# A change to a kernel

A Trainium2 kernel in raw Bass for eight cores. Each change is traced through the code before it is run; then its result is given, and at the end why.

## The inputs

The reference program's inputs, by name, type and shape, before any split over the cores:

~~~text
L0_attn_hidden_states: float32 [8, 2048, 1024]
L0_attn_Wq: float32 [256, 1024]
L0_attn_Wk: float32 [256, 1024]
L0_attn_Wv: float32 [1024, 1024]
L0_attn_Wo: float32 [1024, 1024]
L0_attn_g_weight: float32 [64]
L0_ffn_W1: float32 [4096, 1024]
L0_ffn_b1: float32 [4096]
L0_ffn_W2: float32 [1024, 4096]
L0_ffn_b2: float32 [1024]
~~~

## The kernel

This version passes the check below. Parts that the changes do not touch are left out, as marked.

~~~python
import contextlib
import math
import numpy as np
import concourse.bass as bass
import concourse.mybir as mybir
from concourse.bass_utils import run_bass_kernel_spmd
F32 = mybir.dt.float32
BF16 = mybir.dt.bfloat16
AF = mybir.ActivationFunctionType
ALU = mybir.AluOpType
AX = mybir.AxisListType.X
T = 2048
D = 1024
E = 64
FF = 4096
NT = 16
KD = 8
NI = 32
NJ = 32
SC = 1.0 / math.sqrt(32.0)
BI = 4.0 / math.sqrt(32.0)
KB = 1024
# ... lines 23 to 29 stand in the diff
LN_LATE = {0: 4, 2: 7, 4: 10}
def turned_first(i):
    t = ln_tile(i - 1) if i else None
    return () if t is None else (t,)
def turned_late(i):
    return (LN_LATE[i],) if i in LN_LATE else ()
# ... lines 36 to 39 left out
def side_unit(i):
    B, ph = i // 4, i % 4
# ... lines 42 to 48 left out
    elif B == 4 and ph in (0, 2):
        return (("vv", 24), None, ("qv", B + 1))[ph]
    elif B < 7 and ph in (1, 2):
# ... lines 52 to 55 left out
def value_unit(n):
    if not 16 <= n < 28:
        return own_unit(n)
    m, r = divmod(n - 16, 4)
    return (("vv", n), ("vv", n - 1), ("qv", (2, 3, 5)[m]), ("v1", n))[r]
# ... lines 61 to 81 stand in the diff
            order += [("th", 0)]
    return order + [("wo", 29), ("wo", 30), ("wo", 31)]
UNITS = unit_table()
UID = {u: n for n, u in enumerate(UNITS)}
A_DONE = []
D_DONE = []
for _kind, _n in UNITS:
# ... lines 89 to 95 stand in the diff
LAST_ON_PAIR = [max([m for m in range(n) if PAIR_NO[m] == PAIR_NO[n]], default=None)
                for n in range(len(UNITS))]
LOADS = [("a1", n) for n in range(16)] + [("t1", n) for n in range(12)]
LOADS += [("t2", 0), ("t1", 12), ("t2", 1), ("t1", 13), ("t2", 2), ("t1", 14),
          ("t2", 3), ("t1", 15)]
LOADS += [("t2", n) for n in range(4, 16)]
LID = {x: n for n, x in enumerate(LOADS)}
STG = [n % 2 for n in range(28)] + [None] * (len(LOADS) - 28)
# ... lines 104 to 108 left out
GP_Q = {3: 1, 6: 2, 10: 3, 14: 4, 18: 5, 22: 6, 26: 7}
GP_LOADS = {8: [0, 1], 25: [16], 26: [17], 30: [18]}
for _n in range(2, 16):
    GP_LOADS[9 + _n] = GP_LOADS.get(9 + _n, []) + [_n]
GP_LOADS[25] = [16]
# ... lines 114 to 121 stand in the diff
NG = 2 * NU
PRODUCTS = ("P1", "P7", "P5", "P6", "P2", "P4", "P3")
def up_order():
    order = []
    for g in range(NG):
        for name in PRODUCTS:
            if name not in ("P7", "P4"):
                order.append((g, name))
            elif g >= 2:
                order.append((g - 1, name))
        if g == 0:
            order += [(0, "P7"), (0, "P4")]
    return order + [(NG - 1, "P7"), (NG - 1, "P4")]
# ... lines 135 to 150 left out
COPY_NO = {n: k + 1 for k, n in enumerate(COPIED)}
def out_no(q, name):
    return 4 * q + [x[0] for x in OUT[4 * q:4 * q + 4]].index(name)
LAST_OF = {"C11": "P2", "C22": "P7", "C12": "P3", "C21": "P4"}
ROW_SUM_AT = {21: "T1", 23: "T2", 25: "T4", 27: "T3"}
SIGN_AT = {22: 0, 24: 1, 26: 2, 28: 3, 29: 4, 30: 5, 31: 6}
def build_program():
# ... lines 158 to 161 left out
    wo_d = nc.dram_tensor("wo", [KD, 2, 128, 512], F32, kind="ExternalInput").ap()
    g_d = nc.dram_tensor("g128", [128, 1], F32, kind="ExternalInput").ap()
    w1_d = nc.dram_tensor("w1r", [16, 4, 128, 512], F32, kind="ExternalInput").ap()
    b1_d = nc.dram_tensor("b1r", [128, 32], F32, kind="ExternalInput").ap()
    w2_d = nc.dram_tensor("w2r", [16, 4, 128, 512], F32, kind="ExternalInput").ap()
# ... lines 167 to 169 left out
    def at(name, shape, dt, off_kb):
        return nc.alloc_sbuf_tensor_at(name, shape, dt,
                                       offset=SBUF_BASE + int(off_kb * KB))
# ... lines 173 to 206 left out
    xn_tm = at("xn_tm", [128, 2, D], BF16, 200)
    ident = at("ident", [128, 128], BF16, 196.25)
# ... lines 209 to 211 left out
    wo = at("wo_sb", [128, KD, D], BF16, 100)
    yT = at("yT", [128, NT, KD, 128], BF16, 116)
# ... lines 214 to 217 left out
    kf0 = at("kf0", [128, 2, 8, 8, 16], BF16, 172)
    kf1 = at("kf1", [128, 2, 2, 128], BF16, 176)
    qf0 = at("qf0", [128, 2, 8, 128], BF16, 177)
    Am = at("Am", [128, 2, 8, 128], BF16, 181)
    qf1 = at("qf1", [128, 2, 2, 512], BF16, 185)
# ... lines 223 to 229 stand in the diff
    tril05 = at("tril05", [128, 128], BF16, 197.75)
    tio = at("tio", [128, 8, 16], F32, 198)
    Ix = at("Ix", [128, 8, 25], BF16, 198.5)
    Bh = at("Bh", [128, 8], F32, 199)
    mio = at("mio", [128, 2, 4], F32, 199.25)
    mtmp = at("mtmp", [128, 4], F32, 199.5)
    m1 = at("m1", [128, 2, 4], F32, 199.75)
    C_G, C_EPS, C_BI, C_Z, C_O, C_J = 0, 1, 2, 3, 4, 12
# ... lines 238 to 241 left out
    C_MV = 104
    C_SD = 108
    C_RC = 110
    C_SS = 112
    C_SR = 128
    C_RI = 144
    C_ONES = 256
    def cc(col, n=1):
        return consts[:, col:col + n]
# ... lines 251 to 253 left out
    pST = nc.alloc_psum_tensor("pST", [128, 1024], F32)
    pY = nc.alloc_psum_tensor("pY", [128, 1024], F32)
# ... lines 256 to 272 left out
    def bank(key, half=0):
        t = (pSS, pW, pY)[PAIR_NO[UID[key]]]
        return t[:, 512 * half:512 * half + 512]
    def banks(key):
        return (pSS, pW, pY)[PAIR_NO[UID[key]]][:]
    ctx = contextlib.ExitStack()
    def S(name):
        return ctx.enter_context(nc.semaphore(name))
    class Ring:
        def __init__(self, name, k):
            self.s = [S(f"{name}{n}") for n in range(k)]
# ... lines 284 to 286 left out
            e.wait_ge(*ring_done(self, i))
    dC = S("dC"); dB2 = S("dB2"); dX = Ring("dX", 4); dA2 = Ring("dA2", 3)
    dQK = [S("dQK0"), S("dQK1")]; dV0 = [S("dV0a"), S("dV0b")]; dV1 = [S("dV1a"), S("dV1b")]; dWO = S("dWO")
    dQS = S("dQS"); dQP = S("dQP"); dQR = S("dQR"); dLD = Ring("dLD", 3)
# ... lines 291 to 304 stand in the diff
    dC12 = S("dC12"); dC22 = S("dC22"); sTS = S("sTS")
    sWA = S("sWA"); sWS = S("sWS"); sTW = S("sTW"); sTWA = S("sTWA"); sHA = S("sHA")
    sH = {"S1": S("sH1"), "S2": S("sH2"), "S3": S("sH3"), "S4": S("sH4")}
    dHS = [S("dHS0"), S("dHS1")]; dHL = Ring("dHL", 16)
    class Waits:
# ... lines 310 to 318 left out
        def ahead(self, *pairs):
            left = self.unmet(pairs)
            for s, v in left[:-1]:
                self.wait_ge(s, v)
            return left[-1] if left else None
        def on(self, ins, pair):
            if pair is not None and self.unmet([pair]):
                ins._wait_ge(*pair)
                self.met[pair[0].name] = pair[1]
            return ins
# ... lines 329 to 331 left out
    def filled(key):
        return pWU, UID[key] + 1
    def emptied(key):
        pairs = []
        if "A" in EMPTIED_BY[key[0]]:
            pairs.append((aW, A_DONE[UID[key]]))
        if "D" in EMPTIED_BY[key[0]]:
            pairs.append((dW, D_DONE[UID[key]]))
        return pairs
    def left_by(key):
        m = LAST_ON_PAIR[UID[key]]
        return [] if m is None else emptied(UNITS[m])
# ... lines 344 to 351 left out
    def unit_filled(e, key):
        e.wait_ge(*filled(key))
# ... lines 354 to 359 left out
    def product(e, g, name):
        e.wait_ge(pP, UP_NO[(g, name)])
    def down_product(e, q, name):
        e.wait_ge(pD, DOWN_NO[(q, name)])
# ... lines 364 to 371 left out
    def turned(e, t):
        if t < T_PE:
            e.wait_ge(aT, t + 1)
# ... lines 375 to 377 left out
    def values(n):
        return v2[:, n - 16, :] if 16 <= n < 28 else vk[:, n % 2, 0:512]
# ... lines 380 to 384 left out
    def sync_stream(e):
# ... lines 386 to 388 left out
        def x_next(t):
            e.wait_ge(sXN, t + 1)
# ... lines 391 to 398 left out
        e.dma_start(out=cc(C_G), in_=g_d).then_inc(dC, 16)
# ... lines 400 to 451 left out
    def gp_stream(e):
# ... lines 453 to 464 left out
        e.memset(qf1[:].rearrange("p a g t -> p (a g t)"), 1.0).then_inc(sMS, 1)
# ... lines 466 to 475 left out
        def wo_in(n):
# ... lines 477 to 480 left out
            ).then_inc(dWO, 16)
        def load(n):
            kind, u = LOADS[n]
            before = [m for m in range(n) if STG[m] == STG[n]]
            if before:
                was, wu = LOADS[before[-1]]
                if was == "a1" and wu in A1_DVE:
                    e.wait_ge(sA1D, A1_DVE.index(wu) + 1)
                elif was == "a1":
                    e.wait_ge(sA1, A1_ACT.index(wu) + 1)
# ... lines 491 to 496 left out
            src = w1_d[u] if kind in ("a1", "t1") else w2_d[u]
            e.dma_start(out=stg[STG[n]][:].rearrange("p (m f) -> p m f", m=4, f=512),
                        in_=src.rearrange("m p f -> p m f")).then_inc(dL[STG[n]], 16)
        for i in range(NI):
# ... lines 501 to 514 left out
            if i == 10:
                e.dma_start(out=b2bc[:], in_=b2_d.broadcast_to([128, D])).then_inc(dB2, 16)
# ... lines 517 to 542 left out
    def vec_stream(e):
        w = Waits(e)
        su = [0]
        def pub(ins):
            su[0] += 1
            ins.then_inc(sSU, 1)
        def fence():
            e.wait_ge(sSU, su[0])
        def ln_a(t):
            s6 = C_ST + 12 * (t % 2)
            w.on(e.bn_stats(cc(s6, 6), xr[:, t % 4, 0:512]),
                 ring_done(dX, t)).then_inc(sLB, 1)
            e.bn_stats(cc(s6 + 6, 6), xr[:, t % 4, 512:1024]).then_inc(sLB, 1)
# ... lines 556 to 569 stand in the diff
        pub(e.memset(cc(C_EPS), 1e-5))
        pub(e.memset(cc(C_BI), BI))
        pub(e.memset(cc(C_Z), 0.0))
        pub(e.memset(cc(C_O), 1.0))
        pub(e.memset(consts[:, C_ONES:C_ONES + 128], 1.0))
        e.wait_ge(sIO, 2)
        t2 = tio[:].rearrange("p a b -> p (a b)")
        pub(e.tensor_single_scalar(ident[:], t2, 0.0, ALU.is_equal))
        pub(e.tensor_single_scalar(Ix[:, :, 0:16], tio[:], 0.0, ALU.is_equal))
        pub(e.tensor_single_scalar(Ix[:, :, 16:25], tio[:, :, 0:9], 0.0,
                                   ALU.is_equal))
        pub(e.tensor_single_scalar(htmp[:], hio[:], 0.0, ALU.is_ge))
        fence()
        pub(e.scalar_tensor_tensor(hmask[:], hio[:], 15.0, htmp[:], ALU.is_le,
                                   ALU.mult))
        pub(e.tensor_reduce(Bh[:], Ix[:, :, 0:16], AX, ALU.add))
# ... lines 586 to 610 left out
        pub(e.tensor_scalar(mtmp[0:32], mio[0:32, 0, :], 0.0, 1.0 / 32, ALU.is_ge,
                            ALU.mult))
        pub(e.tensor_scalar(mtmp[32:64], mio[32:64, 0, :], 32.0, 1.0 / 32, ALU.is_ge,
                            ALU.mult))
        pub(e.tensor_scalar(mtmp[64:128], mio[64:128, 1, :], 0.0, 0.25, ALU.is_ge,
                            ALU.mult))
        fence()
        pub(e.scalar_tensor_tensor(m1[0:32, 0, :], mio[0:32, 0, :], 7.0, mtmp[0:32],
                                   ALU.is_le, ALU.mult))
        pub(e.scalar_tensor_tensor(m1[32:64, 1, :], mio[32:64, 0, :], 39.0,
                                   mtmp[32:64], ALU.is_le, ALU.mult))
        pub(e.scalar_tensor_tensor(
            m1[64:128, :, :], mio[64:128, 1, :].unsqueeze(1).broadcast_to([64, 2, 4]),
            15.0, mtmp[64:128].unsqueeze(1).broadcast_to([64, 2, 4]), ALU.is_le,
            ALU.mult))
# ... lines 626 to 631 stand in the diff
                 filled((kind, 0))).then_inc(dW, 1)
        def empty_qk(B):
            w.on(e.tensor_copy(qkT[:, B % 2, :, :].rearrange("p a t -> p (a t)"),
                               banks(("qk", B))), filled(("qk", B))).then_inc(dW, 1)
        def empty_kx(n):
            key = own_unit(n)
            if key[0] == "vk":
                w.on(e.tensor_copy(vk[:, n % 2, 512:1024], bank(key, 1)),
                     filled(key)).then_inc(dW, 1)
        def empty_v(B):
            w.on(e.tensor_copy(values(side_value(B)), bank(("qv", B), 1)),
                 filled(("qv", B))).then_inc(dW, 1)
        def features_k(i):
            b = i % 2
            key = own_unit(i)
            p = (dW, D_DONE[UID[key]]) if key[0] == "vk" else emptied(key)[0]
# ... lines 648 to 651 left out
            e.tensor_tensor(
# ... lines 653 to 655 left out
                ALU.mult)
            e.tensor_tensor(
# ... lines 658 to 660 left out
                ALU.mult)
            o1 = kf1[:, b, :, :]
            q1 = list(o1.ap[0])
            e.tensor_tensor(
                bass.AP(o1.tensor, o1.offset, [q1, [160, 2], [8, 4], [1, 8]]),
                bass.AP(k16.tensor, k16.offset, [p0, [256, 2], [64, 4], [1, 8]]),
                bass.AP(k16.tensor, k16.offset + 8, [p0, [256, 2], [64, 4], [1, 8]]),
                ALU.mult)
            e.tensor_copy(
# ... lines 670 to 690 stand in the diff
            p = w.ahead(*sent, filled(("wo", i)))
            w.on(e.tensor_tensor(rst[:, c % 3, :], banks(("wo", i)), b2bc[:],
                                 ALU.add), p).then_inc(dW, 1)
        def abs_sum(key, col):
            w.on(e.tensor_reduce(cc(col), stg[STG[LID[key]]][:], AX, ALU.add,
                                 apply_absolute_value=True), loaded(key)).then_inc(sA1D, 1)
        def sum_part(i):
            if i in A1_SLOT and A1_SLOT.index(i) in A1_DVE:
                n = A1_SLOT.index(i)
                abs_sum(("a1", n), C_A1 + n)
        def abs_sum2(n):
            w.on(e.tensor_reduce(cc(C_A2 + n), stg2[n % 3][:], AX, ALU.add,
                                 apply_absolute_value=True),
                 ring_done(dA2, n)).then_inc(sA2[1], 1)
        def threshold(src, n, col):
            e.tensor_scalar(cc(C_TH), src, 1.0 / (FF * D), 1e-8, ALU.mult,
                            ALU.max).then_inc(sTH, 1)
            e.wait_ge(sTH, n + 1)
            e.tensor_scalar(cc(col), cc(C_TH), 0.5, None, ALU.mult).then_inc(sTC, 1)
            e.tensor_scalar(cc(col + 1), cc(C_TH), -0.5, None,
                            ALU.mult).then_inc(sTC, 1)
            e.wait_ge(sTC, 2 * n + 2)
        tern = [0]
        def ternary(dst, key, col, done, part=slice(0, 2048)):
            src = stg[STG[LID[key]]][:, part]
            dst = dst[:, part]
# ... lines 717 to 719 left out
            last = w.on(e.scalar_tensor_tensor(dst, src, cc(col), dst, ALU.is_gt,
# ... lines 721 to 742 left out
        def ternary2(u):
            p = w.ahead(loaded(("t2", u)), (sSG, u + 1))
            dst = wr[u][:].rearrange("p j f -> p (j f)")
# ... lines 746 to 765 left out
        def add12(g):
            p = w.ahead((aU2, g + 1), made(g, "P3"))
            b = up_bank(g, "C12")
            w.on(e.tensor_tensor(b, b, u2[:, g % 2, :], ALU.add), p).then_inc(dC12, 1)
        def add22(g):
# ... lines 771 to 773 left out
            w.on(e.tensor_tensor(up_bank(g, "C22"), up_bank(g, "C21"), s5[:, g % 2, :],
                                 ALU.add), p).then_inc(dC22, 1)
        empty_first("q", 0)
        p, = emptied(("q", 0))
        for h in range(8):
            w.on(e.tensor_scalar(qblk[:, 0, h, :], qkT[:, 0, 0, :], hmask[:, h:h + 1],
                                 None, ALU.mult), p).then_inc(dQM, 1)
# ... lines 781 to 783 left out
        for i in range(NI):
            B = i // 4
            b = i % 2
            if i in LN_LATE:
                ln_b(LN_LATE[i])
            if i == 0:
                empty_kx(0)
# ... lines 791 to 798 stand in the diff
                w.on(e.tensor_tensor(
                    st1[:].rearrange("p g (j f) -> p g j f", j=4, f=E),
                    pST[:, 512:1024].rearrange("p (g j f) -> p g j f", g=2, j=4, f=E),
                    m1[:].unsqueeze(3).broadcast_to([128, 2, 4, E]),
# ... lines 803 to 829 stand in the diff
                e.wait_ge(sA1, len(A1_ACT))
                e.wait_ge(sA1D, len(A1_DVE))
                e.tensor_reduce(cc(C_S1), cc(C_A1, 16), AX, ALU.add).then_inc(sTR, 1)
            if i == TH_SLOT:
                unit_filled(w, ("th", 0))
                e.tensor_copy(cc(C_S1), bank(("th", 0))[:, 0:1]).then_inc(dW, 1)
                unit_emptied(w, ("th", 0))
                threshold(cc(C_S1), 0, C_T1)
            if i in (28, 29):
# ... lines 839 to 845 stand in the diff
        add22(0)
        empty_wo(29)
        ternary1(1)
        empty_wo(30)
        empty_wo(31)
        sums1(1)
        for g in range(2, NG):
# ... lines 853 to 860 left out
            elif 4 <= g <= 28 and g % 2 == 0:
# ... lines 862 to 864 left out
            if g == 20:
                e.wait_ge(sA2[0], 8)
                e.wait_ge(sA2[1], 8)
                e.tensor_reduce(cc(C_S2), cc(C_A2, 16), AX, ALU.add).then_inc(sTR, 1)
            if g == 21:
                e.wait_ge(pTH, 1)
# ... lines 871 to 891 left out
        def own_sum(ins):
            hs[0] += 1
            ins.then_inc(sHA, 1)
        def sums_h(q, name):
# ... lines 896 to 902 left out
            for jh in range(2):
# ... lines 904 to 906 left out
                if name == "S1":
                    ins = e.tensor_tensor(s1, a21, a22, ALU.add)
                elif name == "S2":
                    ins = e.tensor_tensor(s2, s1, a11, ALU.subtract)
                elif name == "S3":
                    ins = e.tensor_tensor(a21, a11, a21, ALU.subtract)
                else:
                    ins = e.tensor_tensor(s4, a12, s2, ALU.subtract)
# ... lines 915 to 928 left out
        def out_part(n):
# ... lines 930 to 932 left out
            if n in COPY_NO:
                full = [(aE, COPY_NO[n])]
            else:
                full = [ring_done(dO, n - 4), down_made(q, name if q < 2 else LAST_OF[name])]
            src = r if n in COPY_NO else down_bank(
                q, "C21" if q >= 2 and name == "C22" else name)
            if q >= 2 and name in ("C22", "C12"):
                kept, done, no = ((ds5, aD5, 1) if name == "C22" else (du2, aDU, 2))
                p = w.ahead((done, q - 1), *full)
                w.on(e.tensor_tensor(r, src, kept[:], ALU.add), p).then_inc(dRU, 1)
                full = [(dRU, 2 * (q - 2) + no)]
                src = r
            p = w.ahead(ring_done(dLD, n), *full)
            w.on(e.tensor_tensor(r, src, ld[n % 3][:], ALU.add), p).then_inc(dOE, 1)
# ... lines 947 to 952 left out
        for q in range(2, 8):
            more = q + 1 < 8
            if more:
# ... lines 956 to 960 left out
            out_part(4 * q + 2)
            if more:
                sums_h(q + 1, "S4")
            out_part(4 * q + 3)
# ... lines 965 to 974 stand in the diff
                ins = e.copy(vk[:, n % 2, 0:512], bank(key))
            else:
                ins = e.copy(vk[:, n % 2, 512:1024], bank(key))
            w.on(ins, filled(key)).then_inc(aW, 1)
        def empty_turned(t):
            w.on(e.copy(xnT[:, t, :, :].rearrange("p k f -> p (k f)"),
                        banks(("t", t))), filled(("t", t))).then_inc(aW, 1)
        def features_q(n):
            w.on(e.activation(qf0[:, n % 2, :, :].rearrange("p h f -> p (h f)"),
                              banks(("q2", n)), AF.Square),
                 filled(("q2", n))).then_inc(aW, 1)
        def empty_side(key):
            kind, n = key
            p = filled(key)
            if kind == "vv":
                ins = w.on(e.copy(v2[:, n - 16:n - 14, :].rearrange("p c f -> p (c f)"),
                                  banks(key)), p)
            elif kind == "v1":
                ins = w.on(e.copy(v2[:, n - 16, :], bank(key)), p)
            else:
                w.on(e.activation(qf1[0:32, n % 2, 0, :], bank(key)[0:32, :],
                                  AF.Square), p)
# ... lines 997 to 1006 stand in the diff
                 loaded(key)).then_inc(done, 1)
        def sum_part(i):
# ... lines 1009 to 1025 stand in the diff
        w.wait_ge(dC, 32)
        empty_side(("qg", 0))
        for i in range(NI):
            b = i % 2
            w.on(e.activation(Am[:, b, :, :].rearrange("p h f -> p (h f)"),
# ... lines 1031 to 1060 stand in the diff
                sum_part(i)
            if side_unit(i) is not None and side_unit(i)[0] != "qk":
                empty_side(side_unit(i))
        def seed(g):
            free = []
            if g == 2:
                free = emptied(("wo", 30))
            elif g:
                free = [(aG, 2 * set_before(g) + 2)]
            p = w.ahead(*free, made(g, "P1"))
            w.on(e.copy(up_bank(g, "C21"), up_bank(g, "C11")), p).then_inc(aSD, 1)
        def keep5(g):
            p = w.ahead(*([(dC22, g - 1)] if g >= 2 else []), made(g, "P5"))
            w.on(e.copy(s5[:, g % 2, :], up_bank(g, "C12")), p).then_inc(aS5, 1)
        def keep_u2(g):
            p = w.ahead(*([(dC12, g - 1)] if g >= 2 else []), made(g, "P6"))
            w.on(e.copy(u2[:, g % 2, :], up_bank(g, "C21")), p).then_inc(aU2, 1)
        def gelu(g, par):
            u, p = g // 2, g % 2
            j = 2 * u + par
            free = [(dHS[par], 16 * u)] if p and u else []
            full = [(dC22, g + 1), made(g, "P4")] if par else [(dC12, g + 1)]
            q = w.ahead(*free, *full)
            if p:
                dst = hst[:, par, :].rearrange("p (k h t) -> p h k t", k=4, h=2, t=128)
            else:
                dst = hP[j // 16][:, :, j % 16, :, :].rearrange("p k h t -> p h k t")
            w.on(e.activation(dst, set_of(g)[par][:].rearrange("p (h k t) -> p h k t",
                                                               h=2, k=4, t=128),
                              AF.Gelu, bias=cc(C_B1 + j)), q).then_inc(aG, 1)
# ... lines 1091 to 1094 left out
        def sign2(u):
# ... lines 1096 to 1111 left out
            w.on(e.activation(wr[u][:].rearrange("p j f -> p (j f)"),
                              stg[STG[LID[("t2", u)]]][:], AF.Sign,
                              bias=cc(C_T2)), loaded(("t2", u))).then_inc(sSG, 1)
# ... lines 1115 to 1119 left out
        def copy_out(n):
            q = n // 4
            name = OUT[n][0]
            p = w.ahead(ring_done(dO, n - 4) if n >= 4 else (sT2, 16),
                        down_made(q, name if q < 2 else LAST_OF[name]))
            src = "C21" if q >= 2 and name == "C22" else name
# ... lines 1126 to 1135 stand in the diff
        keep5(1)
        keep_u2(1)
        for g in range(2, NG):
            seed(g)
            spill(g - 2, 1)
# ... lines 1141 to 1157 left out
        for q in range(2, 8):
# ... lines 1159 to 1165 left out
            w.on(e.copy(ds5[:], down_bank(q, "C12")), down_made(q, "P5")).then_inc(aD5, 1)
            if q > 2:
                evicted(w, q - 1, "C12")
            w.on(e.copy(du2[:], down_bank(q, "C21")), down_made(q, "P6")).then_inc(aDU, 1)
# ... lines 1170 to 1172 left out
    def ten_stream(e):
        w = Waits(e)
        def proj_q_or_k(dst, B, o, p=None):
            hf, t0 = B // 4, 4 * (B % 4)
            for kd in range(KD):
                mm = w.on(e.matmul(dst, wqk[:, hf, kd, o:o + 128],
# ... lines 1179 to 1181 left out
        def proj_v(dst, n, free=()):
            hf, c = n // 16, n % 16
            p = w.ahead(*((sem, 16) for sem in (dV0, dV1)[hf]), turned_pair(c), *free)
            for kd in range(KD):
                mm = w.on(e.matmul(dst, xnT[:, c, kd, :], wv[:, hf, kd, :],
                                   start=(kd == 0), stop=(kd == KD - 1)), p)
            return mm
        def own(n):
            key = own_unit(n)
            B, c4 = n // 4, n % 4
            free = left_by(key)
            if key[0] != "kx":
                mm = proj_v(bank(key), n, free)
            if key[0] != "v":
                p = w.ahead(*emptied(("qk" if B else "k", B)), *free)
                mm = w.on(e.matmul(bank(key, 1 if key[0] == "vk" else 0),
                                   qkT[:, B % 2, 1, 128 * c4:128 * c4 + 128],
                                   KX[:].rearrange("p h f -> p (h f)"),
                                   start=True, stop=True), p)
            mm.then_inc(pWU, 1)
        def spread_q(n):
            key = ("q2", n)
            B, c4 = n // 4, n % 4
            p = w.ahead(*emptied(("qk" if B else "q", B)), *left_by(key))
            for h in range(8):
                mm = w.on(e.matmul(banks(key)[:, 128 * h:128 * h + 128],
                                   L0[:, h, :, :].rearrange("p o i -> p (o i)"),
                                   qkT[:, B % 2, 0, 128 * c4:128 * c4 + 128],
                                   start=True, stop=True), p)
            mm.then_inc(pWU, 1)
        def turn(dst, t, free=()):
            p = w.ahead((sXN, t + 1), *free)
            for kd in range(KD):
                mm = w.on(e.matmul(dst[:, 128 * kd:128 * kd + 128],
# ... lines 1216 to 1227 stand in the diff
            p = w.ahead((dQK[0], 16), turned_pair(3))
            proj_q_or_k(bank((kind, 0)), 0, o, p).then_inc(pWU, 1)
        def side(key):
            kind, n = key
            free = left_by(key)
            if kind == "qk":
                p = w.ahead((dQK[n // 4], 16), turned_pair(4 * (n % 4) + 3), *free)
                proj_q_or_k(bank(key, 0), n, 0, p)
                mm = proj_q_or_k(bank(key, 1), n, 128)
            elif kind == "vv":
                proj_v(bank(key, 0), n, free)
                mm = proj_v(bank(key, 1), n + 1)
            elif kind == "v1":
                mm = proj_v(bank(key), n, free)
            else:
                p = w.ahead(*emptied(("qk" if n else "q", n)), *free)
                mm = w.on(e.matmul(bank(key)[0:64, :], L1[:].rearrange("p h i -> p (h i)"),
                                   qkT[:, n % 2, 0, :], start=True, stop=True), p)
                if kind == "qv":
                    mm = proj_v(bank(key, 1), side_value(n))
            mm.then_inc(pWU, 1)
        def scores(i):
            B, c4 = i // 4, i % 4
            key = ("s", i)
            ready = []
            if c4 == 0 and B == 0:
                ready = [(dQM, 8), *emptied(("k", 0))]
            elif c4 == 0:
                ready = [*emptied(("qk", B)), (dQS, 16 * (8 - Q_SHARE) * B),
                         (dQP, 16 * Q_SHARE * B)]
            p = w.ahead(*ready, *left_by(key))
            for n in range(2):
                mm = w.on(e.matmul(bank(key, n),
                                   qkT[:, B % 2, 1, 128 * c4:128 * c4 + 128],
                                   qblk[:, B % 2, 4 * n:4 * n + 4,
# ... lines 1263 to 1296 stand in the diff
            b = i % 2
            first = i % 16 == 0
            for h in range(8):
                w.on(e.matmul(pST[:, E * h:E * h + E],
                              kf0[:, b, h, :, :].rearrange("p o i -> p (o i)"),
                              values(i)[:, E * h:E * h + E], start=(first and h == 0),
                              stop=True, skip_group_check=True), (dKF, updates(i)))
            for g in range(2):
                mm = e.matmul(pST[:, 512 + 256 * g:768 + 256 * g], kf1[:, b, g, :],
                              values(i)[:, 256 * g:256 * g + 256],
                              start=(first and g == 0), stop=True,
                              skip_group_check=True)
            mm.then_inc(pU, 1)
        def proj_out(i):
# ... lines 1311 to 1317 stand in the diff
                                       wo[:, k, 512 * dh:512 * dh + 512],
                                       start=(k == 0), stop=(k == KD - 1)), p)
            mm.then_inc(pWU, 1)
        w.wait_ge(sSU, N_FIRST)
        for t in range(T_PE):
            turn(TURN[t][:], t).then_inc(pT, 1)
# ... lines 1324 to 1326 left out
        for i in range(NI):
            more = i + 1 < NI
            scores(i)
            if i == 0:
                own(0)
                own(1)
                w.wait_ge(sSU, N_SETUP)
            y_before(i)
            for t in turned_first(i):
                turn_unit(t)
# ... lines 1337 to 1358 stand in the diff
            if i == TH_SLOT:
                p = w.ahead(*left_by(("th", 0)), (sTR, 1))
                w.on(e.matmul(bank(("th", 0))[:, 0:1], consts[:, C_ONES:C_ONES + 128],
                              cc(C_S1), start=True, stop=True), p).then_inc(pWU, 1)
        def up(g, name):
            u, p = g // 2, g % 2
            m = set_before(g)
            waits = []
# ... lines 1367 to 1373 stand in the diff
                    waits += [(aG, 2 * m + 1)]
            elif name == "P5":
                waits = [(sWS, u + 1)]
                if g < 2:
                    waits += [(sTS, 4 * g + 4)]
            elif name == "P4":
                waits = [(dC22, g + 1)]
            elif name == "P6":
                waits = [(aSD, g + 1)]
            elif name == "P3":
                waits = [(aS5, g + 1)]
            elif name == "P7":
                waits = [(aU2, g + 1)]
            elif name == "P2" and g == 21:
                w.wait_ge(aG, 2 * m + 2)
                w.wait_ge(sTR, 2)
                e.matmul(up_bank(g, "C22")[:, 0:1], consts[:, C_ONES:C_ONES + 128],
                         cc(C_S2), start=True, stop=True).then_inc(pTH, 1)
            dst = up_bank(g, {"P1": "C11", "P2": "C11", "P5": "C12", "P3": "C12",
# ... lines 1393 to 1395 left out
            last = w.ahead(*waits)
            for kd in range(4):
# ... lines 1398 to 1401 left out
                elif name == "P3":
                    rows = xnT[:, b, 4 + kd, :]
                elif name == "P7":
# ... lines 1405 to 1407 left out
                mm = w.on(e.matmul(dst, w1c[u % 3][:, blk, 128 * kd:128 * kd + 128], rows,
                                   start=(kd == 0 and name in ("P1", "P5")),
                                   stop=(kd == 3), skip_group_check=True), last)
            mm.then_inc(pP, 1)
        for g in range(NG):
            for name in PRODUCTS:
                if name not in ("P7", "P4"):
                    up(g, name)
                elif g >= 2:
# ... lines 1417 to 1423 stand in the diff
                proj_out(31)
        up(NG - 1, "P7")
        def plain(q, u):
            last = w.ahead((sT2, u + 1),
                           *([(aG, 2 * NG - 2 + 2 * q)] if u == 0 else []))
            for par in range(2):
                for half in range(2):
                    for dh in range(2):
                        name = (("C11", "C12"), ("C21", "C22"))[half][dh]
                        mm = w.on(e.matmul(down_bank(q, name), h_part(q, u, par, half),
# ... lines 1434 to 1436 left out
                                           skip_group_check=True), last)
                        if u == NU - 1 and par == 1:
                            mm.then_inc(pD, 1)
            if q == 1 and u < NU - 1:
                mm.then_inc(pDU, 1)
# ... lines 1442 to 1447 left out
        def down(q, name):
# ... lines 1449 to 1467 left out
            dst = down_bank(q, {"P1": "C11", "P2": "C11", "P5": "C12", "P3": "C12",
                                "P6": "C21", "P7": "C21", "P4": "C21"}[name])
            for u in range(NU):
# ... lines 1471 to 1475 left out
                cols = {"P1": wr[u][:, 0, :], "P2": wr[u][:, 2, :], "P3": wr[u][:, 3, :],
# ... lines 1477 to 1482 left out
                mm = w.on(e.matmul(dst, rows, cols,
                                   start=(u == 0 and name in ("P1", "P5")),
                                   stop=(u == NU - 1), skip_group_check=True), p)
            mm.then_inc(pD, 1)
# ... lines 1487 to 1497 left out
def kernel(L0_attn_hidden_states, L0_attn_Wq, L0_attn_Wk, L0_attn_Wv,
# ... lines 1499 to 1509 left out
    wo = packed(f32(L0_attn_Wo).T.reshape(KD, 128, 2, 512).transpose(0, 2, 1, 3))
# ... lines 1511 to 1526 left out
~~~

## The check

Each version is built for the chip and then run in the instruction-level simulator with its race detector on. The run must end, and the outputs must be finite and agree with the reference within bounds. A version can fail by a data race, a semaphore race, a deadlock, NaN or inf, wrong values, a read of memory that it has not written, or a refusal by the build. The simulator fills memory that was never written with NaN and refuses most reads of bytes that still belong to an earlier tile.

## Change 1, to the kernel above

~~~diff
--- before.py
+++ after.py
@@ -23,7 +23,7 @@
 SBUF_BASE = 16512
 EMPTIED_BY = {"q": "D", "k": "D", "qk": "D", "qg": "A", "qv": "AD", "s": "A",
               "vk": "AD", "v": "A", "kx": "A", "q2": "A", "vv": "A", "v1": "A", "t": "A",
-              "wo": "D", "th": "D"}
+              "wo": "D", "th": "D", "r": "A"}
 TH_SLOT = 26
 def ln_tile(i):
     return {0: 5, 1: 6, 2: 8, 3: 9}.get(i, i + 7 if i <= 8 else None)
@@ -61,21 +61,27 @@
 def square_unit(B):
     return ("qv" if B in (2, 3, 5) else "qg", B)
 N_FIRST = 17
-N_SETUP = 26
+N_SETUP = 29
 def unit_table():
     order = [("q", 0), ("k", 0), ("qg", 0)]
     for i in range(NI):
         order += [("s", i)]
+        if 16 <= i < 31:
+            order += [("r", i - 1)]
         if i == 0:
             order += [("vk", 0)]
         order += [("t", t) for t in turned_first(i)]
         if i + 1 < NI:
             order += [own_unit(i + 1)]
+            if 1 <= i < 16:
+                order += [("r", i - 1)]
             if (i + 1) % 16:
                 order += [("q2", i + 1)]
         order += [("t", t) for t in turned_late(i)]
         if i >= 19:
             order += [("wo", i - 3)]
+        if i == 31:
+            order += [("r", 30)]
         if side_unit(i) is not None:
             order += [side_unit(i)]
         if i == TH_SLOT:
@@ -89,7 +95,7 @@
     A_DONE.append((A_DONE[-1] if A_DONE else 0) + ("A" in EMPTIED_BY[_kind]))
     D_DONE.append((D_DONE[-1] if D_DONE else 0) + ("D" in EMPTIED_BY[_kind]))
 PAIR_NO = [(n - UID[("s", 31)]) % 2 for n in range(len(UNITS))]
-assert PAIR_NO[UID[("wo", 28)]] == 1
+assert PAIR_NO[UID[("wo", 28)]] == 1 and PAIR_NO[UID[("r", 30)]] == 0
 PAIR_NO[UID[("wo", 29)]] = 1
 PAIR_NO[UID[("wo", 30)]] = 2
 PAIR_NO[UID[("wo", 31)]] = 1
@@ -114,8 +120,8 @@
 GP_LOADS[26] = [17]
 T_PE = 4
 A1_SLOT = list(range(10, 26))
-A1_DVE = list(range(6)) + list(range(6, 16, 2))
-A1_ACT = list(range(7, 16, 2))
+A1_DVE = list(range(11)) + [12, 14]
+A1_ACT = [11, 13, 15]
 def updates(i):
     return i + 1 if i < 15 else i
 NU = 16
@@ -223,7 +229,8 @@
     st0 = at("st0", [128, 512], BF16, 189)
     st1 = at("st1", [128, 2, 256], BF16, 190)
     ysq = at("ysq", [128, 512], BF16, 191)
-    ytm = at("ytm", [128, 2, 512], BF16, 192)
+    rb = at("rb", [128, 512], F32, 192)
+    eb = at("eb", [128, 128], BF16, 197.5)
     L0 = at("L0", [128, 8, 8, 16], BF16, 194)
     L1 = at("L1", [128, 8, 8], BF16, 196)
     KX = at("KX", [128, 8, 64], BF16, 196.5)
@@ -291,14 +298,14 @@
     dRS = Ring("dRS", 3); dO = Ring("dO", 4);
     dL = [S(f"dL{n}") for n in range(6)]
     sIO = S("sIO"); gMK = S("gMK"); sMS = S("sMS"); sSU = S("sSU")
-    sLB = S("sLB"); sLA = S("sLA"); sLS = S("sLS"); sLR = S("sLR"); sXN = S("sXN")
+    sLB = S("sLB"); sLA = S("sLA"); sLS = S("sLS"); sLN = S("sLN"); sXN = S("sXN")
     pWU = S("pWU"); pYD = S("pYD"); pU = S("pU")
-    pYT = S("pYT"); pTH = S("pTH"); pT = S("pT"); pP = S("pP"); pD = S("pD"); pDU = S("pDU")
-    aT = S("aT"); aYT = S("aYT"); aW = S("aW"); aYS = S("aYS"); aRS = S("aRS"); aS0 = S("aS0")
+    pTH = S("pTH"); pT = S("pT"); pP = S("pP"); pD = S("pD"); pDU = S("pDU")
+    aT = S("aT"); aW = S("aW"); aYS = S("aYS"); aLN = S("aLN"); aRS = S("aRS"); aS0 = S("aS0")
     sA1 = S("sA1"); sA1D = S("sA1D"); sA2 = [S("sA2a"), S("sA2d")]; sSG = S("sSG"); sRW = S("sRW"); aG = S("aG")
     aSD = S("aSD"); aS5 = S("aS5"); aU2 = S("aU2")
     aDS = S("aDS"); aE = S("aE"); aD5 = S("aD5"); aDU = S("aDU")
-    dQM = S("dQM"); dW = S("dW"); dKF = S("dKF"); dRD = S("dRD"); dRC = S("dRC")
+    dQM = S("dQM"); dW = S("dW"); dKF = S("dKF"); pR = S("pR")
     dNM = S("dNM"); dS1 = S("dS1"); sTR = S("sTR"); sTH = S("sTH"); sTC = S("sTC")
     sT1 = S("sT1"); sT2 = S("sT2"); sTA = S("sTA")
     dRB = S("dRB");  dOE = S("dOE"); dRU = S("dRU")
@@ -556,14 +563,12 @@
             w.on(e.bn_aggr(cc(C_MV + 2 * (t % 2), 2), cc(s6, 12)),
                  (sLB, 2 * t + 2)).then_inc(sLA, 1)
         def ln_b(t):
-            w.on(e.reciprocal(cc(C_RC + t % 2), cc(C_SD + t % 2)),
-                 (sLS, t + 1)).then_inc(sLR, 1)
             free = []
             if t >= T_PE + 2:
                 free = [filled(("t", t - 2))]
             elif t >= 2:
                 free = [(pT, t - 1)]
-            p = w.ahead(*free, (sLR, t + 1))
+            p = w.ahead(*free, (sLS, t + 1))
             w.on(e.tensor_scalar(xn_tm[:, t % 2, :], xr[:, t % 4, :],
                                  cc(C_MV + 2 * (t % 2)), cc(C_RC + t % 2),
                                  ALU.subtract, ALU.mult), p).then_inc(sXN, 1)
@@ -626,6 +631,10 @@
         pub(e.memset(m1[32:33, 0, :], 1.0))
         pub(e.memset(m1[0:1, 1, :], 1.0))
         pub(e.tensor_scalar(tril05[:], t2, 0.0, 0.5, ALU.is_ge, ALU.mult))
+        pub(e.memset(eb[:], 0.0))
+        fence()
+        pub(e.memset(eb[0:64, 0:64], 1.0 / E))
+        pub(e.memset(eb[64:128, 64:128], 1.0 / E))
         assert su[0] == N_SETUP
         def empty_first(kind, half):
             w.on(e.tensor_copy(qkT[:, 0, half, :], bank((kind, 0))),
@@ -670,21 +679,12 @@
                 bass.AP(o1.tensor, o1.offset + 64, [q1, [128, 2], [16, 4], [1, 16]]),
                 bass.AP(k16.tensor, k16.offset, [p0, [256, 2], [64, 4], [1, 16]])
             ).then_inc(dKF, 1)
-        def rms_and_scale(i):
-            b = i % 2
-            ri = cc(C_RI + 8 * b, 8)
-            w.on(e.reciprocal(ri, cc(C_SR + 8 * b, 8)), (aRS, i + 1)).then_inc(dRC, 1)
-            turned_out = [(pYT, i - 1)] if i >= 2 else []
-            p = w.ahead(*turned_out, (dRC, i + 1))
-            w.on(e.tensor_tensor(
-                ytm[:, b, :].rearrange("p (h f) -> p h f", h=8, f=E),
-                pY[:, 512 * b:512 * b + 512].rearrange("p (h f) -> p h f", h=8, f=E),
-                ri.unsqueeze(2).broadcast_to([128, 8, E]), ALU.mult), p).then_inc(dNM, 1)
-        def square_sums(i):
-            b = i % 2
-            w.on(e.tensor_reduce(cc(C_SS + 8 * b, 8),
-                                 ysq[:].rearrange("p (h f) -> p h f", h=8, f=E),
-                                 AX, ALU.add), (aYS, i + 1)).then_inc(dRD, 1)
+        def scale_y(i):
+            w.on(e.scalar_tensor_tensor(
+                yT[:, i % 16, 4 * (i // 16):4 * (i // 16) + 4, :].rearrange(
+                    "p b t -> p (b t)"),
+                pY[:, 512 * (i % 2):512 * (i % 2) + 512], cc(C_G), rb[:],
+                ALU.mult, ALU.mult), (aRS, i + 1)).then_inc(dNM, 1)
         def empty_wo(i):
             c = i - 16
             sent = [ring_done(dRS, c - 3)] if c >= 3 else [(dB2, 16)]
@@ -791,8 +791,6 @@
                 features_k(0)
             if ln_tile(i) is not None:
                 ln_a(ln_tile(i))
-            if 1 <= i < 19:
-                rms_and_scale(i - 1)
             if i + 1 < NI:
                 empty_kx(i + 1)
             if i % 16 < 15:
@@ -803,27 +801,22 @@
                     ALU.mult), (pU, updates(i))).then_inc(dS1, 1)
             if (i + 1) % 16 < 15 and i + 1 < NI:
                 features_k(i + 1)
+            if i:
+                scale_y(i - 1)
             if ln_tile(i) is not None:
                 ln_b(ln_tile(i))
             if i < 19:
-                if i >= 13:
-                    sum_part(i)
-                square_sums(i)
                 if side_unit(i) is not None and side_unit(i)[0] == "qk":
                     empty_qk(B + 1)
                 if side_unit(i) is not None and side_unit(i)[0] == "qv":
                     empty_v(B + 1)
-                if i < 13:
-                    sum_part(i)
             else:
-                rms_and_scale(i - 1)
-                sum_part(i)
                 if i in ROW_SUM_AT:
                     row_sum(ROW_SUM_AT[i], 0)
                 empty_wo(i - 3)
-                square_sums(i)
                 if side_unit(i) is not None and side_unit(i)[0] == "qk":
                     empty_qk(B + 1)
+            sum_part(i)
             if i + 1 in LN_LATE:
                 ln_a(LN_LATE[i + 1])
             if i == TH_SLOT - 1:
@@ -839,7 +832,7 @@
                 ternary1(0, slice(1024 * (i - 28), 1024 * (i - 27)))
             if i == 30:
                 sums1(0)
-        rms_and_scale(31)
+        scale_y(31)
         for name in ("T1", "T2", "T4", "T3"):
             row_sum(name, 1)
         add12(0)
@@ -965,10 +958,12 @@
     def sca_stream(e):
         w = Waits(e)
         w.wait_ge(sSU, 4)
-        e.activation(cc(C_J), cc(C_Z), AF.Sqrt)
-        def ln_sqrt(t):
-            w.on(e.activation(cc(C_SD + t % 2), cc(C_MV + 2 * (t % 2) + 1), AF.Sqrt,
-                              bias=cc(C_EPS)), (sLA, t + 1)).then_inc(sLS, 1)
+        e.activation(cc(C_J), cc(C_O), AF.Ln)
+        def ln_root(t):
+            w.on(e.activation(cc(C_SD + t % 2), cc(C_MV + 2 * (t % 2) + 1), AF.Ln,
+                              bias=cc(C_EPS)), (sLA, t + 1)).then_inc(sLN, 1)
+            w.on(e.activation(cc(C_RC + t % 2), cc(C_SD + t % 2), AF.Exp, scale=-0.5),
+                 (sLN, t + 1)).then_inc(sLS, 1)
         def empty_own(n):
             key = own_unit(n)
             if key[0] in ("vk", "v"):
@@ -997,10 +992,16 @@
                 ins = e.activation(qf1[32:64, n % 2, 1, :], bank(key)[32:64, :],
                                    AF.Square)
             ins.then_inc(aW, 1)
-        def rms_sqrt(i):
-            w.on(e.activation(cc(C_SR + 8 * (i % 2), 8), cc(C_SS + 8 * (i % 2), 8),
-                              AF.Sqrt, scale=1.0 / E, bias=cc(C_EPS)),
-                 (dRD, i + 1)).then_inc(aRS, 1)
+        def rms_log(i):
+            src = pY[:, 0:512] if i == 31 else bank(("r", i))
+            p = w.ahead(*([(dNM, i)] if i else []), (pR, i + 1))
+            ins = w.on(e.activation(rb[:], src, AF.Ln, bias=cc(C_EPS)), p)
+            ins.then_inc(aLN, 1)
+            if i < 31:
+                w.on(e.copy(cc(C_J), cc(C_Z)), (aLN, i + 1)).then_inc(aW, 1)
+        def rms_exp(i):
+            w.on(e.activation(rb[:], rb[:], AF.Exp, scale=-0.5),
+                 (aLN, i + 1)).then_inc(aRS, 1)
         def abs_sum(key, col, done):
             buf = stg[STG[LID[key]]][:]
             w.on(e.activation(buf, buf, AF.Abs, accum_out=cc(col)),
@@ -1009,17 +1010,12 @@
             if i in A1_SLOT and A1_SLOT.index(i) in A1_ACT:
                 n = A1_SLOT.index(i)
                 abs_sum(("a1", n), C_A1 + n, sA1)
-        def empty_y(i):
-            w.on(e.mul(yT[:, i % 16, 4 * (i // 16):4 * (i // 16) + 4, :].rearrange(
-                           "p b t -> p (b t)"),
-                       pY[:, 512 * (i % 2):512 * (i % 2) + 512], cc(C_G)),
-                 (pYT, i + 1)).then_inc(aYT, 1)
         def turn_out(t):
             w.on(e.copy(xnT[:, t, :, :].rearrange("p k f -> p (k f)"),
                         TURN[t][:]), (pT, t + 1)).then_inc(aT, 1)
-        ln_sqrt(0)
+        ln_root(0)
         for t in range(1, 4):
-            ln_sqrt(t)
+            ln_root(t)
             turn_out(t - 1)
         turn_out(3)
         w.wait_ge(sMS, 3)
@@ -1031,30 +1027,33 @@
                               banks(("s", i)), AF.Square, bias=cc(C_BI),
                               scale=SC), filled(("s", i))).then_inc(aW, 1)
             if i in LN_LATE:
-                ln_sqrt(LN_LATE[i])
+                ln_root(LN_LATE[i])
             if i == 0:
                 empty_own(0)
             for t in turned_first(i):
                 empty_turned(t)
-            if 1 <= i < 19:
-                rms_sqrt(i - 1)
+            if 16 <= i < 31:
+                rms_log(i - 1)
             if i + 1 < NI:
                 empty_own(i + 1)
+            if 1 <= i < 16:
+                rms_log(i - 1)
+            if 1 <= i < 31:
+                rms_exp(i - 1)
             if ln_tile(i) is not None:
-                ln_sqrt(ln_tile(i))
+                ln_root(ln_tile(i))
             if i % 16 < 15:
                 w.on(e.mul(st0[:], pST[:, 0:512], 1.0 / 32),
                      (pU, updates(i))).then_inc(aS0, 1)
-            if i >= 19:
-                rms_sqrt(i - 1)
             if (i + 1) % 16 and i + 1 < NI:
                 features_q(i + 1)
             for t in turned_late(i):
                 empty_turned(t)
+            if i == 31:
+                rms_log(30)
+                rms_exp(30)
             if i >= 19:
                 sum_part(i)
-            if i:
-                empty_y(i - 1)
             w.on(e.activation(ysq[:], pY[:, 512 * b:512 * b + 512],
                               AF.Square), (pYD, i + 1)).then_inc(aYS, 1)
             if i < 19:
@@ -1126,10 +1125,10 @@
             w.on(e.copy(ob[:, n % 4, :], down_bank(q, src)), p).then_inc(aE, 1)
         seed(0)
         keep5(0)
-        rms_sqrt(31)
+        rms_log(31)
+        rms_exp(31)
         w.wait_ge(dC, 32)
         keep_u2(0)
-        empty_y(31)
         gelu(0, 0)
         gelu(0, 1)
         seed(1)
@@ -1216,12 +1215,14 @@
                                    xn_tm[:, t % 2, 128 * kd:128 * kd + 128], ident[:],
                                    start=True, stop=True), p)
             return mm
-        def turn_y(i):
-            for k in range(4):
-                mm = w.on(e.matmul(pY[:, 512 * (i % 2) + 128 * k:512 * (i % 2) + 128 * k + 128],
-                                   ytm[:, i % 2, 128 * k:128 * k + 128], ident[:],
-                                   start=True, stop=True), (dNM, i + 1))
-            mm.then_inc(pYT, 1)
+        def mean_squares(i):
+            if i == 31:
+                dst, free = pY[:, 0:512], [(dNM, 31)]
+            else:
+                dst, free = bank(("r", i)), left_by(("r", i))
+            p = w.ahead(*free, (aYS, i + 1))
+            mm = w.on(e.matmul(dst, eb[:], ysq[:], start=True, stop=True), p)
+            mm.then_inc(pR, 1)
         def turn_unit(t):
             turn(banks(("t", t)), t, left_by(("t", t))).then_inc(pWU, 1)
         def first(kind, o):
@@ -1263,34 +1264,38 @@
                                         128 * c4:128 * c4 + 128],
                                    start=True, stop=True), p)
             mm.then_inc(pWU, 1)
+        def y_pair(i, k):
+            o = 512 * (i % 2) + 128 * k
+            return pY[:, o:o + 128]
+        def y_head(i, h):
+            return y_pair(i, h // 2)[64 * (h % 2):64 * (h % 2) + 64, :]
         def y_before(i):
             b, B, c4 = i % 2, i // 4, i % 4
-            yb = pY[:, 512 * b:512 * b + 512]
-            p = w.ahead(*emptied(value_unit(i)), *([(aYT, i - 1)] if i >= 2 else []))
-            w.on(e.matmul(yb, tril05[:], values(i), start=True, stop=False,
-                          skip_group_check=True), p)
+            cols = slice(128 * c4, 128 * c4 + 128)
+            p = w.ahead(*emptied(value_unit(i)), *([(dNM, i - 1)] if i >= 2 else []))
+            for k in range(4):
+                w.on(e.matmul(y_pair(i, k), values(i)[:, 128 * k:128 * k + 128],
+                              tril05[:], start=(k == 0), stop=False,
+                              skip_group_check=True), p)
             if i % 16 == 0:
                 return
             small = []
             if c4 == 0 or i % 16 == 1:
                 small = [*emptied(square_unit(B)), (dQR, 32 * (B + 1))]
             p = w.ahead(*small, (dS1, updates(i - 1)))
-            for g in range(2):
-                w.on(e.matmul(yb[:, 256 * g:256 * g + 256],
-                              qf1[:, B % 2, g, 128 * c4:128 * c4 + 128],
-                              st1[:, g, :], start=False, stop=False,
+            for k in range(4):
+                w.on(e.matmul(y_pair(i, k),
+                              st1[:, k // 2, 128 * (k % 2):128 * (k % 2) + 128],
+                              qf1[:, B % 2, k // 2, cols], start=False, stop=False,
                               skip_group_check=True), p)
             p = w.ahead((aS0, updates(i - 1)), *emptied(("q2", i)))
             for h in range(8):
-                w.on(e.matmul(yb[:, E * h:E * h + E], qf0[:, b, h, :],
-                              st0[:, E * h:E * h + E], start=False, stop=False,
-                              skip_group_check=True), p)
+                w.on(e.matmul(y_head(i, h), st0[:, E * h:E * h + E], qf0[:, b, h, :],
+                              start=False, stop=False, skip_group_check=True), p)
         def y_within(i):
-            b = i % 2
-            yb = pY[:, 512 * b:512 * b + 512]
             for h in range(8):
-                mm = w.on(e.matmul(yb[:, E * h:E * h + E], Am[:, b, h, :],
-                                   values(i)[:, E * h:E * h + E], start=False, stop=True,
+                mm = w.on(e.matmul(y_head(i, h), values(i)[:, E * h:E * h + E],
+                                   Am[:, i % 2, h, :], start=False, stop=True,
                                    skip_group_check=True), (gMK, i + 1))
             mm.then_inc(pYD, 1)
         def update(i):
@@ -1311,7 +1316,7 @@
             key = ("wo", i)
             c = i - 16
             free = [] if i == 30 else left_by(key)
-            p = w.ahead((dWO, 64), (aYT, 32 if i == 30 else i + 1), *free)
+            p = w.ahead((dWO, 64), (dNM, 32 if i == 30 else i + 1), *free)
             for dh in range(2):
                 for k in range(KD):
                     mm = w.on(e.matmul(bank(key, dh), yT[:, c, k, :],
@@ -1337,22 +1342,21 @@
             if i < 16:
                 if i:
                     own(i + 1)
+                    mean_squares(i - 1)
                 if i < 15:
                     update(i)
-            elif i < 19:
+            elif more:
+                mean_squares(i - 1)
                 update(i)
                 own(i + 1)
-            elif more:
-                own(i + 1)
-                update(i)
             if (i + 1) % 16 and more:
                 spread_q(i + 1)
             for t in turned_late(i):
                 turn_unit(t)
             if i >= 19:
                 proj_out(i - 3)
-            if i:
-                turn_y(i - 1)
+            if not more:
+                mean_squares(30)
             y_within(i)
             if side_unit(i) is not None:
                 side(side_unit(i))
@@ -1367,7 +1371,7 @@
             if name == "P1":
                 waits = [(sT1, u + 1)]
                 if g == 0:
-                    waits += emptied(("s", 31))
+                    waits += emptied(("r", 30))
                 elif g == 2:
                     waits += emptied(("wo", 31))
                 else:
@@ -1417,7 +1421,7 @@
                     up(g - 1, name)
             if g == 0:
                 proj_out(29)
-                turn_y(31)
+                mean_squares(31)
                 up(0, "P7")
                 proj_out(30)
                 up(0, "P4")
~~~

### Trace

1. Hunks in order.
   - `EMPTIED_BY` gains `"r": "A"`.
   - `N_SETUP` goes 26 to 29, and `unit_table` gains units `("r", i)` on the rotating PSUM pairs.
   - The `PAIR_NO` assertion grows.
   - `A1_DVE`/`A1_ACT` are redistributed.
   - SBUF: `ytm` goes, `rb` enters at 192 KB and `eb` at 197.5 KB.
   - Semaphores: `sLR`, `pYT`, `aYT`, `dRD`, `dRC` go; `sLN`, `aLN`, `pR` come.
   - DVE: `ln_b` loses its reciprocal, `eb` is set up, and `scale_y` replaces `rms_and_scale`/`square_sums`.
   - ScalarE: `ln_root`, `rms_log` and `rms_exp` come in; `empty_y` goes.
   - TensorE: `mean_squares` replaces `turn_y`, and the y products are transposed, landing in `pY` feature-major. `proj_out` now waits on `dNM`, and `P1` at g = 0 on `emptied(("r", 30))`.

2. Setup count and space. New lines: one memset of `eb`, a `fence()`, then two memsets: 3 `pub`s, and 26 + 3 = 29. `KX` is 8*64*2 = 1024 bytes from 196.5, ending at 197.5. `eb` is 256 bytes, ending at 197.75 where `tril05` starts. `rb` is 512*4 = 2048 bytes, 192 to 194, where `L0` starts. `eb` is read by `mean_squares(0)` in trip 1, after PE's `w.wait_ge(sSU, N_SETUP)` in trip 0. The fence orders the two corner memsets after the zero. This closes.

3. LayerNorm. `ln_root(t)` writes `C_SD` with Ln and increments `sLN`; the Exp waits `(sLN, t + 1)`, writes `C_RC` and increments `sLS`. `ln_b` waits `(sLS, t + 1)` and reads `C_RC`. exp(-0.5*ln(var+eps)) is the reciprocal root, and Exp with Ln share a table set by the Trainium skill's ScalarE page. The explicit waits matter, since consecutive instructions give no data visibility. The main loop issues `ln_a(t)`, then `ln_b(t)`. The prologue order is left out; nothing printed contradicts it.

4. A1 lists. DVE has 11 + 2 = 13 indices (0 to 10, 12, 14) and ACT has 11, 13, 15: 16 in all, disjoint. The ACT sums fall at slots 21, 23, 25, all at or above 19, where ScalarE calls `sum_part`. DVE now calls it once on every trip. This closes.

5. The y orientation. `y_pair(i, k)` puts values as the stationary operand [128 tokens, 128 features] and `tril05` as moving: output [features, tokens]. `start=(k == 0)` clears the bank's bits over all four quadrants, since 128 output partitions are written; k = 1..3 then find clear bits and overwrite. The PSUM page's zero-region rule supports this. `y_head` lands on partitions 0 or 64 with 64 output rows. Reuse of the `pY` half waits `(dNM, i - 1)`, meaning `scale_y(i-2)` is done. That half's ysq read is earlier in the chain `aYS`, `pR`, `aLN`, `aRS`, `dNM`. This closes.

6. `rb` and `ysq`. `rms_log(i)` waits `(dNM, i)`, so `scale_y(i-1)` has read `rb`. `rms_exp` waits `(aLN, i + 1)`. ScalarE overwrites `ysq` with block i only after `rms_log(i-1)` waited `(pR, i)`, so TensorE has finished reading it. This closes.

7. The r units' empty side. `A_DONE` counts one `aW` per r unit. `rms_log` for i < 31 pays it with `w.on(e.copy(cc(C_J), cc(C_Z)), (aLN, i + 1)).then_inc(aW, 1)`. The place in ScalarE's stream matches the table: trip 1 has s1, t5, own 2, r0, q2(2); trip 16 has s16, r15, own 17. So `aW` stays in step.

8. The r units' fill side. Does TensorE pay one `pWU` per r unit? `UID = {u: n for n, u in enumerate(UNITS)}` numbers r units with the others, and `filled(key)` is `pWU, UID[key] + 1`. The other fillers end `.then_inc(pWU, 1)`: `first`, `own`, `spread_q`, `side`, `scores`, `turn_unit`, `proj_out`, `th`. `mean_squares` is printed whole and ends `mm.then_inc(pR, 1)`. It adds nothing to `pWU`. Since `pWU` matched the unit numbers before the change, no left-out unchanged line can supply the missing counts. After r0, `pWU` is one short for every later unit.

9. Does one short stop anything, or only delay? Trip 1: own(2) precedes r0, so it is met exactly. `q2(2)` then asks for UID+1 while its own increment brings `pWU` only to UID. ScalarE's `features_q(2)` must wait until the next incrementing unit (a side unit if trip 1 has one, else s2). Units alternate over two pairs, so unit n waits for n-2 to be emptied, not n-1. Each consumer wakes one unit late, and this trip only slips.

10. Trip 2. `LN_LATE` aside, `turned_first(2)` is `ln_tile(1)` = 6, so the order is s2, t6, own(3), r1, q2(3). Let own(3) have number n; r1 is n+1, q2(3) is n+2. After TensorE finishes own(3), r0 is still unpaid, so `pWU` = n. ScalarE's `empty_own(3)` waits `pWU >= n + 1`. TensorE next runs `mean_squares(1)`: its `left_by` is t6, number n-1, whose consumer needs `pWU >= n`, which is met. It increments `pR` only. `update(2)` increments `pU`. Then `spread_q(3)` calls `left_by(("q2", 3))`, whose last user of the pair is n, own(3), so it waits `aW` (and `dW` if own(3) is a `vk`) for that emptying. The copy waits for `pWU = n + 1`; the only next increment of `pWU` is the one at the end of `spread_q(3)` itself.

11. Could another path break it? `rms_log(1)` sits behind `empty_own(3)` in ScalarE's stream. No other printed line increments `pWU`, and TensorE cannot pass its own wait. If anything stalled sooner in trip 2, the stall would be of the same kind. Late wakes never let a consumer read early, so the short count brings no race before it.

12. Later places, briefly. `emptied(("r", 30))` for `P1` at g = 0 matches the assertion that r30 is on pair 0. `mean_squares(31)` uses `pY[:, 0:512]` after `(dNM, 31)`. Neither is reached.

13. Weighing. Memory, setup counts, y layout and `aW` all hold on the lines printed. The missing `pWU` increments are certain on every schedule and bite by trip 2 of 32: TensorE waits for own(3) to be emptied, while ScalarE waits for a count that only TensorE's blocked unit can raise. The expected failure is a deadlock.

Verdict before the run: it deadlocks (chance of passing: 4 in 100).

### Result

The version deadlocked.

~~~text
DeadlockException: Deadlock detected!
simulate(): machine quiescent with 19 timeline(s) still parked — deadlock:
  core 0 I-164: parked on SemWait { wait: SyncWait { sync_type: semaphore, id: 143, ant_name: Some("sXN"), wait_mode: sem_ge_imm, wait_value: Some(9), wait_reg: None }, receive_overhead_ns: 0 }
  core 0 I-4677: parked on SemWait { wait: SyncWait { sync_type: semaphore, id: 144, ant_name: Some("pWU"), wait_mode: sem_ge_imm, wait_value: Some(16), wait_reg: None }, receive_overhead_ns: 7 }
  core 0 I-5674: parked on SemWait { wait: SyncWait { sync_type: semaphore, id: 144, ant_name: Some("pWU"), wait_mode: sem_ge_imm, wait_value: Some(16), wait_reg: None }, receive_overhead_ns: 8 }
[cut]
~~~

## Trying a fix

Steps 8 to 10 found it: `mean_squares` never pays `pWU` for its r unit. I-4677 and I-5674 wait for `pWU` 16, likely own(3)'s two emptiers. `sXN` 9 on I-164 is tile 8, not yet normalised. The message is cut. With `filled(key)` left as it is, a repair must count r0 to r30 in `pWU`.

~~~diff
--- before.py
+++ after.py
@@ -995,5 +995,6 @@
         def rms_log(i):
             src = pY[:, 0:512] if i == 31 else bank(("r", i))
-            p = w.ahead(*([(dNM, i)] if i else []), (pR, i + 1))
+            full = filled(("r", i)) if i < 31 else (pR, 1)
+            p = w.ahead(*([(dNM, i)] if i else []), full)
             ins = w.on(e.activation(rb[:], src, AF.Ln, bias=cc(C_EPS)), p)
             ins.then_inc(aLN, 1)
@@ -1223,5 +1224,5 @@
             p = w.ahead(*free, (aYS, i + 1))
             mm = w.on(e.matmul(dst, eb[:], ysq[:], start=True, stop=True), p)
-            mm.then_inc(pR, 1)
+            mm.then_inc(pWU if i < 31 else pR, 1)
         def turn_unit(t):
             turn(banks(("t", t)), t, left_by(("t", t))).then_inc(pWU, 1)
~~~

Each r unit now adds one to `pWU` at its place in the table, and `rms_log` waits for that count, so `ysq` and `rb` stay ordered. `pR` keeps only block 31, with count 1. Each matmul still carries one increment. No space changes. The risks are faults hidden behind trip 2: left-out buffers that overlap `rb`, the repeated scratch writes to `C_J`, and the handover of `pY` near block 31. The printed waits there look sound, so passing is likelier than not. Chance of passing: 77 in 100.

The patched version passed the check.

The pass confirms that paying `pWU` for r0 to r30 ends the deadlock and that nothing hidden behind trip 2 fails the check; the patched version was not run on a chip. The patch cures the fault and gives up no part of the change. The two hunks were not tested apart. Tying 16 to own(3) guesses that left-out lines give trips 0 and 1 no side unit.

## Why change 1 failed

The rule that decides the case comes from the code: `filled(key)` returns `pWU, UID[key] + 1`, so a unit's number presumes one `pWU` increment for every unit up to and including it. Before the change every kind in the table had a filler ending in `.then_inc(pWU, 1)`; `turn_y` wrote `pY` outside the table and could use its own `pYT`. A chip would hang too: the Trainium skill's page on debugging hangs lists unsatisfiable semaphore waits as a cause.

The trace in hindsight. The trace's verdict was right. Step 8 found the missing increment and step 10 closed the cycle.

Step 8 is false in "one short for every later unit": r1 is unpaid too, so units after r1 would be two short, and all 31 r units unpaid would leave the count 31 short. The shortage is one at own(3), where the consumers stall, and two once `mean_squares(1)` has passed, so the outcome stands.

Step 9's alternative, a side unit in trip 1 or else s2, leans towards s2 but is not settled by printed lines: counted without side units own(3) is unit 15, and two waits for 16 fit it if it is a `vk` unit, which both ScalarE and DVE empty. Step 3 left the prologue order open and step 12 set block 31's path aside as not reached; the patched version ran through both and passed.

To carry over. When a change adds units to a numbered table whose waits derive from position, check that each new unit's producer increments the shared fill semaphore as well as its consumer the emptied one, and run the count through the first reuse of that unit's PSUM pair.
